# A change to a kernel

A Trainium2 kernel in raw Bass. Each change is traced through the code before it is run; then its result is given, and at the end why.

## The inputs

The reference program's inputs, by name, type and shape:

~~~text
L0_attn_x: float32 [4, 1024, 128]
L0_attn_ln1_w: float32 [128]
L0_attn_ln1_b: float32 [128]
L0_attn_in_proj_w: float32 [644, 128]
L0_attn_conv_w: float32 [384, 4]
L0_attn_conv_b: float32 [384]
L0_attn_dt_bias: float32 [4]
L0_attn_A_log: float32 [4]
L0_attn_D: float32 [4]
L0_attn_norm_w: float32 [256]
L0_attn_out_proj_w: float32 [128, 256]
L0_attn_ln2_w: float32 [128]
L0_attn_ln2_b: float32 [128]
L0_attn_mlp_w1: float32 [512, 128]
L0_attn_mlp_b1: float32 [512]
L0_attn_mlp_w2: float32 [128, 512]
L0_attn_mlp_b2: float32 [128]
L0_ffn_Wg: float32 [8, 128]
L0_ffn_W1: float32 [8, 512, 128]
L0_ffn_b1: float32 [8, 512]
L0_ffn_Wo: float32 [128, 256]
L0_ffn_bo: float32 [128]
L0_c: float32 [4, 128]
L0_wmod: float32 [128, 768]
~~~

## The kernel

This version passes the check below. Parts that the changes do not touch are left out, as marked.

~~~python
from contextlib import ExitStack
import concourse.bass as bass
from concourse import mybir
F32 = mybir.dt.float32
F32R = mybir.dt.float32r
ALU = mybir.AluOpType
ACT = mybir.ActivationFunctionType
AX = mybir.AxisListType
P = 128
LN_EPS = 1e-5
TOPK_EPS = 1e-9
PAD = -3.0e38
TAKEN = 3.0e38
ATANH = (13, 11, 9, 7, 5, 3)
DT_STEPS = 8 + len(ATANH)
GATE_STEPS = 9
GATE_EXP = 3
EVENTS = """
x_loaded xa_stats xa_mv xa_var xa_rstd xa_norm xa_scaled h_ready xr_loaded h_kept
h_stats h_mv h_var h_rstd n1_ready n1T_ps u_ready uhi_ready ulo_ready
dt_ps dt_chain dt_exp a_ready xbc_ps xbc_read conv_tap halo_saved z_ps z_silu xs_silu bc_silu
xtm_ps xdt_ready btm_ps btm_ready cum_ps ecs_ready g_ps gm_ready
# ... lines 23 to 27 left out
x4_stats x4_mv x4_var x4_rstd n4_ready n4T_ps w_ready whi_ready wlo_ready
logit_ps logit_ready gate_chain ex_ready comb_ready combT_ps combT_hi combT_lo
kept combB_ps combB_ready ab_ps tanh_ready aw_ready g_ready acc_added
wo_ps o_bias o_scaled o_ready stored
""".split()
SETUP = "loads silu_c_ready silu_rows_ready mod_ps mod_read masks_filled masks_made split_hi vector_ready scalar_ready gpsimd_ready A_exp setup_chain".split()
N_LOADS = 24
def bcast(ap, where, shape):
    return ap.unsqueeze(where).to_broadcast(shape)
def build(nc, d, out):
    B, T, D = d["x"].shape
    NT = T // P
    E = d["moe_b1"].shape[1]
    DI = d["out_projT"].shape[0]
    NH = d["A_log"].shape[0]
    HD = DI // NH
    NS = (d["conv_w"].shape[1] * P - DI) // 2
    MH = d["mlp_w1T"].shape[1]
    MQ = MH // P
    H2 = d["moe_woT"].shape[0]
    HK = H2 // P
    CB = d["conv_w"].shape[1]
    TAPS = d["conv_w"].shape[2]
    HALO = TAPS - 1
    NU = E * HK
    DP = d["in_projT"].shape[1]
    ZX = DP - NH
    W4 = B * P
    assert D == P and B == 4 and NH == 4 and E == 8 and CB == 3 and HK == 2
    with ExitStack() as ctx:
        def sb(name, shape, dt=F32):
            return ctx.enter_context(nc.sbuf_tensor(name, shape, dt))
# ... lines 60 to 73 left out
        after = sb("after", [P, P])
# ... lines 75 to 93 left out
        H = sb("H", [NS, B, DI]); Hd = sb("Hd", [NS, B, DI])
# ... lines 95 to 98 left out
        NP_ = E + 6
# ... lines 100 to 115 left out
        ring = [ctx.enter_context(nc.psum_tensor(f"ring{i}", [P, W4], F32)) for i in range(3)]
        ab = [ctx.enter_context(nc.psum_tensor(f"ab{i}", [P, W4], F32)) for i in range(4)]
        cbps = ctx.enter_context(nc.psum_tensor("cbps", [P, W4], F32))
        S = {e: ctx.enter_context(nc.semaphore(e)) for e in SETUP + EVENTS}
        block = ctx.enter_context(nc.Block())
        uses = {
            "xtm0": (2, "xdt_ready", 2, 1), "xtm1": (2, "xdt_ready", 2, 2), "btm": (2, "btm_ready", 1, 1),
            "cum": (2, "ecs_ready", 1, 1), "g": (2, "gm_ready", 1, 1),
            "n2T": (1, "v_ready", 1, 1), "seg0": (2, "L_ready", 4, 1), "seg1": (2, "L_ready", 4, 2),
            "int0": (2, "yt_ready", 2, 1), "n1T": (3, "u_ready", 1, 1), "intra0": (2, "yi_read", 2, 1),
            "seg2": (2, "L_ready", 4, 3), "seg3": (2, "L_ready", 4, 4),
            "dt": (3, "dt_chain", DT_STEPS, 1), "int1": (2, "yt_ready", 2, 2),
            "xbc0": (3, "xbc_read", CB, 1), "xbc1": (3, "xbc_read", CB, 2), "xbc2": (3, "xbc_read", CB, 3),
            "intra1": (2, "yi_read", 2, 2),
            "hid0": (1, "gelu_ready", 4, 1), "hid1": (1, "gelu_ready", 4, 2), "hid2": (1, "gelu_ready", 4, 3),
            "hid3": (1, "gelu_ready", 4, 4), "st0": (2, "H_ready", 2, 1), "st1": (2, "H_ready", 2, 2),
            "mlp": (1, "x3_ready", 1, 1), "yzT0": (2, "yzT_ready", 2, 1), "yzT1": (2, "yzT_ready", 2, 2),
            "op": (2, "x2_ready", 1, 1), "z0": (3, "z_silu", 2, 1), "z1": (3, "z_silu", 2, 2),
            "n4T": (1, "w_ready", 1, 1), "logit": (1, "logit_ready", 1, 1), "combT": (1, "combT_lo", 1, 1),
            "out": (0, "o_bias", 1, 1), "spare": None,
        }
        order = list(uses)
        assert len(order) % 3 == 0
        slot = lambda name: ring[order.index(name) % 3]
# ... lines 140 to 152 left out
        bt = lambda b: slice(b * P, (b + 1) * P)
# ... lines 154 to 156 left out
        def wait_before(eng, *waits):
            waits = [(sem, value if isinstance(value, int) else eng.to_reg(value)) for sem, value in waits]
            eng.wait_ge(S["vector_ready"], 1)
            for sem, value in waits:
                eng.wait_ge(sem, value)
        def x_tile(t, n):
            return t[:, bass.ds(n * P, P), :].rearrange("b t d -> t b d")
        def run_bodies(eng, body):
            def live(t):
                return "".join(c for c, ahead in zip("ECMA", range(4)) if 0 <= t + ahead < NT)
            for t in range(-3, 1):
                body(t, live(t))
            with eng.Fori(1, NT - 4) as t:
                body(t, "ECMA")
            for t in range(NT - 4, NT):
                body(t, live(t))
        @block.sync
        def _(sp):
            loads = [
# ... lines 176 to 183 left out
                (b2row[:, :], d["mlp_b2"].unsqueeze(0).to_broadcast([P, D])),
                (wg[:, :], d["gateT"]), (wexp[:, :], d["moe_w1T"]), (b1e[:, :, :], d["moe_b1"]),
                (wo[:, :, :], d["moe_woT"].rearrange("(k p) n -> p k n", p=P)),
                (borow[:, :], d["moe_bo"].unsqueeze(0).to_broadcast([P, D])),
            ]
            assert len(loads) == N_LOADS
            for dst, src in loads:
                sp.dma_start(dst, src).then_inc(S["loads"], 16)
            def load_x(n):
                sp.wait_ge(S["xa_norm"], n)
                sp.dma_start(xt[:, :, :], x_tile(d["x"], n)).then_inc(S["x_loaded"], 16)
            def load_residual(n):
                sp.wait_ge(S["x4_ready"], n)
                sp.dma_start(xr[:, :, :], x_tile(d["x"], n)).then_inc(S["xr_loaded"], 16)
            def store(n):
                sp.wait_ge(S["o_ready"], n + 1)
                sp.dma_start(x_tile(out, n), o[:, :, :]).then_inc(S["stored"], 16)
            def body(t, live):
                if "C" in live:
                    load_residual(t + 1)
                if "A" in live:
                    if not isinstance(t, int) or t + 4 < NT:
                        load_x(t + 4)
                if "E" in live:
                    store(t)
            load_x(0)
            run_bodies(sp, body)
            sp.wait_ge(S["stored"], 16 * NT)
        @block.tensor
        def _(pe):
            def split3(o, ahi, alo, bhi, blo, start=True):
                pe.matmul(o, ahi, bhi, start=start, stop=False, skip_group_check=True)
                pe.matmul(o, ahi, blo, start=False, stop=False, skip_group_check=True)
                return pe.matmul(o, alo, bhi, start=False, stop=True, skip_group_check=True)
            def ring_free(name, n):
                reader = ring_reader(name, n)
                if reader is not None:
                    pe.wait_ge(*reader)
            def setup():
                pe.wait_ge(S["silu_rows_ready"], 1)
                for b in range(B):
                    for part, (c0, cols) in enumerate(((0, 3 * D), (5 * D, D))):
                        k = 2 * b + part
                        if k >= 3:
                            pe.wait_ge(S["mod_read"], k - 2)
                        pe.matmul(ring[k % 3][:, 0:cols], silu_row[:, b, :], wmod[:, c0:c0 + cols],
                                  start=True, stop=True).then_inc(S["mod_ps"], 1)
                pe.wait_ge(S["mod_read"], 2 * B - 2)
                for j in range(2):
                    m = pe.matmul(ring[2 * B % 3][:, j * B:(j + 1) * B], wmod[:, (3 + j) * D:(4 + j) * D], silu_c[:, :],
                                  start=(j == 0), stop=True, skip_group_check=True)
                m.then_inc(S["mod_ps"], 1)
                pe.wait_ge(S["mod_read"], 2 * B + 1)
                pe.wait_ge(S["gpsimd_ready"], 1)
                pe.wait_ge(S["scalar_ready"], 1)
                pe.wait_ge(S["vector_ready"], 1)
            def transposes(name, src):
                for b in range(B):
                    m = pe.transpose(slot(name)[:, bt(b)], src[:, b, :], ident[:, :])
                return m
            def stage_C(n, s):
                if s == 2:
                    ring_free("n2T", n)
                    pe.wait_ge(S["n2_ready"], n + 1)
                    transposes("n2T", x2).then_inc(S["n2T_ps"], 1)
                if s == 8:
                    pe.wait_ge(S["vhi_ready"], n + 1)
                    pe.wait_ge(S["vlo_ready"], n + 1)
                if s in (8, 9):
                    for q in (0, 1) if s == 8 else (2, 3):
                        ring_free(f"hid{q}", n)
                        cols = slice(q * P, (q + 1) * P)
                        split3(slot(f"hid{q}")[:, :], w1m_hi[:, cols], w1m_lo[:, cols], v_hi[:, :], v_lo[:, :])\
                            .then_inc(S["hid_ps"], 1)
                if s == 10:
                    ring_free("mlp", n)
                    pe.wait_ge(S["gelu_ready"], 4 * n + 4)
                    for b in range(B):
                        for q in range(MQ):
                            m = pe.matmul(slot("mlp")[:, bt(b)], gl[:, q, bt(b)], w2m[:, q, :],
                                          start=(b == 0 and q == 0), stop=(q == MQ - 1), skip_group_check=True)
                    m.then_inc(S["mlp_ps"], 1)
                if s == 13:
                    ring_free("n4T", n)
                    pe.wait_ge(S["n4_ready"], n + 1)
                    transposes("n4T", nrm4).then_inc(S["n4T_ps"], 1)
                if s == 14:
                    ring_free("logit", n)
                    pe.wait_ge(S["w_ready"], n + 1)
                    for b in range(B):
                        m = pe.matmul(slot("logit")[:, b * E:(b + 1) * E], w[:, bt(b)], wg[:, :], start=(b == 0), stop=True,
# ... lines 275 to 282 left out
            def stage_M(n, s):
                if s == 0:
# ... lines 285 to 292 left out
                    reader = ring_reader("btm", n)
                    wait_before(pe, (S["bc_silu"], n + 1), *([reader] if reader else []))
                    for b in range(B):
                        m = pe.transpose(slot("btm")[:, b * NS:(b + 1) * NS], Bc[:, bt(b)], ident[0:NS, 0:NS])
                    m.then_inc(S["btm_ps"], 1)
                    pe.wait_ge(S["a_ready"], n + 1)
                    ring_free("cum", n)
                    av = a[:, :, :].rearrange("p b h -> p (b h)")
                    for k, mask in enumerate((upto, after, ones)):
                        m = pe.matmul(slot("cum")[:, k * B * NH:(k + 1) * B * NH], mask[:, :], av, start=(k == 0),
                                      stop=True, skip_group_check=True)
                    m.then_inc(S["cum_ps"], 1)
                if s == 1:
                    ring_free("g", n)
                    for b in range(B):
                        m = pe.matmul(slot("g")[:, bt(b)], Bc[:, bt(b)], Cc[:, bt(b)], start=(b == 0), stop=True,
                                      skip_group_check=True)
                    m.then_inc(S["g_ps"], 1)
                if s in (2, 5):
                    pair = s // 3
                    for q in range(2):
# ... lines 314 to 367 left out
                                          start=(b == 0 and j == 0), stop=(j == 1), skip_group_check=True)
                    m.then_inc(S["op_ps"], 1)
            def stage_A(n, s):
                if s == 3:
                    ring_free("n1T", n)
                    pe.wait_ge(S["n1_ready"], n + 1)
                    transposes("n1T", nrm).then_inc(S["n1T_ps"], 1)
                if s == 5:
                    ring_free("dt", n)
                    pe.wait_ge(S["u_ready"], n + 1)
                    for b in range(B):
                        m = pe.matmul(slot("dt")[:, b * NH:(b + 1) * NH], u[:, bt(b)], wdt[:, :],
                                      start=(b == 0), stop=True, skip_group_check=True)
                    m.then_inc(S["dt_ps"], 1)
                if s == 6:
                    pe.wait_ge(S["ulo_ready"], n + 1)
                    for j in range(CB):
                        ring_free(f"xbc{j}", n)
# ... lines 386 to 395 left out
            def expert_unit(n, un):
                e, k = divmod(un, HK)
                if un == 0:
                    pe.wait_ge(S["whi_ready"], n + 1)
                    pe.wait_ge(S["wlo_ready"], n + 1)
                pe.wait_ge(S["tanh_ready"], NU * n + max(un - 1, 0))
                pe.wait_ge(S["aw_ready"], NU * n + max(un - 1, 0))
                for half in range(2):
                    c0 = e * 2 * H2 + half * H2 + k * P
                    m = split3(ab[2 * (un % 2) + half][:, :], wexp_hi[:, c0:c0 + P], wexp_lo[:, c0:c0 + P],
                               w_hi[:, :], w_lo[:, :])
                m.then_inc(S["ab_ps"], 1)
                if k == 0:
                    if e == 0:
                        pe.wait_ge(S["combT_hi"], n + 1)
                        pe.wait_ge(S["combT_lo"], n + 1)
                    pe.wait_ge(S["combB_ready"], E * n + e)
                    pe.matmul(cbps[:, :], pick_r[:, e, :], combT[:, :], start=True, stop=True).then_inc(S["combB_ps"], 1)
            def expert_out(n):
                pe.wait_ge(S["acc_added"], (NU - HK) * n + NU - HK)
                ring_free("out", n)
                for b in range(B):
                    for k in range(HK):
                        m = pe.matmul(slot("out")[:, bt(b)], acc[:, k, bt(b)], wo[:, k, :], start=(b == 0 and k == 0),
                                      stop=(k == 1), skip_group_check=True)
                m.then_inc(S["wo_ps"], 1)
            def body(t, live):
                for s in range(NU + 1):
                    if "C" in live:
                        stage_C(t + 1, s)
                    if "M" in live:
                        stage_M(t + 2, s)
                    if "A" in live:
                        stage_A(t + 3, s)
                    if "E" in live and s < NU:
                        expert_unit(t, s)
                if "E" in live:
                    expert_out(t)
            setup()
            run_bodies(pe, body)
        @block.scalar
        def _(act):
            f = act.activation
            def setup():
                act.wait_ge(S["loads"], 16 * N_LOADS)
                f(silu_c[:, :], cT[:, :], ACT.Silu).then_inc(S["silu_c_ready"], 1)
                f(wp_hi[:, :], wp[:, 0:ZX], ACT.Copy).then_inc(S["split_hi"], 1)
                f(w1m_hi[:, :], w1m[:, :], ACT.Copy).then_inc(S["split_hi"], 1)
                f(wexp_hi[:, :], wexp[:, :], ACT.Copy).then_inc(S["split_hi"], 1)
                f(A_neg[:, :], A_row[:, :], ACT.Exp).then_inc(S["A_exp"], 1)
                act.wait_ge(S["split_hi"], 3)
                f(b1e_half[:, :, :], b1e[:, :, :], ACT.Copy, scale=0.5).then_inc(S["scalar_ready"], 1)
                act.wait_ge(S["scalar_ready"], 1)
                act.wait_ge(S["gpsimd_ready"], 1)
                act.wait_ge(S["vector_ready"], 1)
            def stage_C(n, s):
# ... lines 452 to 455 left out
                    act.wait_ge(S["v_ready"], n + 1)
                    act.wait_ge(S["hid_ps"], 4 * n)
                    f(v_hi[:, :], v[:, :], ACT.Copy).then_inc(S["vhi_ready"], 1)
                if s in (8, 9):
                    if s == 8:
                        act.wait_ge(S["mlp_ps"], n)
                    for q in (0, 1) if s == 8 else (2, 3):
                        act.wait_ge(S["hid_ps"], 4 * n + q + 1)
                        f(gl[:, q, :], slot(f"hid{q}")[:, :], ACT.Gelu, bias=b1m[:, q:q + 1]).then_inc(S["gelu_ready"], 1)
                if s == 13:
                    act.wait_ge(S["n4T_ps"], n + 1)
                    act.wait_ge(S["wlo_ready"], n)
                    act.wait_ge(S["logit_ps"], n)
                    for b in range(B):
                        m = f(w[:, bt(b)], slot("n4T")[:, bt(b)], ACT.Identity, bias=sbT[:, b:b + 1], scale=cb1T[:, b:b + 1])
                    m.then_inc(S["w_ready"], 1)
                if s == 15:
                    act.wait_ge(S["gate_chain"], GATE_STEPS * n + GATE_EXP)
                    f(ex[:, :, :], exs[:, :, :], ACT.Exp).then_inc(S["ex_ready"], 1)
                if s == 16:
                    act.wait_ge(S["w_ready"], n + 1)
                    act.wait_ge(S["ab_ps"], NU * n)
                    f(w_hi[:, :], w[:, :], ACT.Copy).then_inc(S["whi_ready"], 1)
# ... lines 479 to 481 left out
            def stage_M(n, s):
# ... lines 483 to 504 left out
                if s == 10:
# ... lines 506 to 510 left out
                    for j in range(DI // P):
                        act.wait_ge(S["yzT_ps"], 2 * n + j + 1)
                        f(yzT[:, j, :], slot(f"yzT{j}")[:, :], ACT.Copy).then_inc(S["yzT_ready"], 1)
            def stage_A(n, s):
                if s == 3:
                    act.wait_ge(S["n1T_ps"], n + 1)
                    act.wait_ge(S["ulo_ready"], n)
                    act.wait_ge(S["dt_ps"], n)
                    f(u[:, :], slot("n1T")[:, :], ACT.Identity, bias=ln1b[:, 0:1], scale=ln1w[:, 0:1]).then_inc(S["u_ready"], 1)
                    act.wait_ge(S["u_ready"], n + 1)
                    act.wait_ge(S["z_ps"], 2 * n)
                    f(u_hi[:, :], u[:, :], ACT.Copy).then_inc(S["uhi_ready"], 1)
                if s == 6:
                    act.wait_ge(S["halo_saved"], n)
                    for j in range(CB):
                        act.wait_ge(S["xbc_ps"], CB * n + j + 1)
# ... lines 527 to 544 left out
                if s == 13:
                    act.wait_ge(S["dt_chain"], DT_STEPS * n + 2)
                    f(ew[:, :, :], nab[:, :, :], ACT.Exp).then_inc(S["dt_exp"], 1)
            def expert_unit(n, un):
                e, k = divmod(un, HK)
                if un == 0:
                    act.wait_ge(S["x4_ready"], n + 1)
                    act.wait_ge(S["comb_ready"], n + 1)
                    act.wait_ge(S["o_ready"], n)
                    act.wait_ge(S["o_bias"], n)
                    f(x4k[:, :, :], x4[:, :, :], ACT.Copy)
                    f(csumk[:, :], csum[:, :], ACT.Copy).then_inc(S["kept"], 1)
                if k == 0:
                    act.wait_ge(S["combB_ps"], E * n + e + 1)
                    act.wait_ge(S["aw_ready"], NU * n + HK * max(e - 1, 0))
                    f(combB[:, e % 2, :], cbps[:, :], ACT.Copy).then_inc(S["combB_ready"], 1)
                act.wait_ge(S["ab_ps"], NU * n + un + 1)
                act.wait_ge(S["g_ready"], NU * n + max(un - 1, 0))
                f(tg[:, un % 2, :], ab[2 * (un % 2) + 1][:, :], ACT.Tanh, bias=b1e_half[:, e, HK + k:HK + k + 1], scale=0.5)\
                    .then_inc(S["tanh_ready"], 1)
            def body(t, live):
                for s in range(NU + 1):
                    if "C" in live:
                        stage_C(t + 1, s)
                    if "M" in live:
                        stage_M(t + 2, s)
                    if "A" in live:
                        stage_A(t + 3, s)
                    if "E" in live and s < NU:
                        expert_unit(t, s)
# ... lines 575 to 577 left out
        def _(dve):
# ... lines 579 to 624 left out
            def ln_stats(src, which, mv, n, stats_done, mv_done):
                for b in range(B):
                    m = dve.bn_stats(stats[:, which, b, :], src[:, b, :])
                m.then_inc(stats_done, 1)
                wait_before(dve, (stats_done, n + 1))
                for b in range(B):
                    m = dve.bn_aggr(mv[:, b, :], stats[:, which, b, :])
                m.then_inc(mv_done, 1)
            def ln_norm(dst, src, mv, r):
                for b in range(B):
                    m = ts(dst[:, b, :], src[:, b, :], mv[:, b, 0:1], r[:, b:b + 1], ALU.subtract, ALU.mult)
                return m
            def softplus_and_a(n):
# ... lines 638 to 656 left out
                dve.wait_ge(S["xdt_ready"], 2 * n)
                tt(dt[:, :, :], pl[:, :, :], relu[:, :, :], ALU.add).then_inc(S["dt_chain"], 1)
                dve.wait_ge(S["dt_chain"], at + 2)
                dve.wait_ge(S["m1a_ready"], 4 * n)
                dve.wait_ge(S["cum_ps"], n)
                tt(a[:, :, :], dt[:, :, :], bcast(A_neg[:, :], 1, [P, B, NH]), ALU.mult).then_inc(S["a_ready"], 1)
            def gate(n):
                base = GATE_STEPS * n
                wait_before(dve, (S["logit_ready"], n + 1))
                for b in range(B):
                    m = dve.max(mx[:, b, :], lg[:, b, 0:E])
                m.then_inc(S["gate_chain"], 1)
                dve.wait_ge(S["gate_chain"], base + 1)
                dve.tensor_copy(top[:, :, 0:2], mx[:, :, 0:2]).then_inc(S["gate_chain"], 1)
                tt(exs[:, :, :], lg[:, :, 0:E], mx[:, :, 0:1].to_broadcast([P, B, E]), ALU.subtract).then_inc(S["gate_chain"], 1)
                wait_before(dve, (S["gate_chain"], base + 3))
                for b in range(B):
                    m = dve.match_replace(rep[:, b, :], top[:, b, :], lg[:, b, :], TAKEN)
                m.then_inc(S["gate_chain"], 1)
                dve.wait_ge(S["ex_ready"], n + 1)
                dve.tensor_reduce(Z[:, :], ex[:, :, :], AX.X, ALU.add).then_inc(S["gate_chain"], 1)
                dve.wait_ge(S["gate_chain"], base + 5)
                stt(sel[:, :, :], rep[:, :, 0:E], TAKEN / 2, ex[:, :, :], ALU.is_gt, ALU.mult).then_inc(S["gate_chain"], 1)
                dve.wait_ge(S["gate_chain"], base + 6)
                dve.tensor_reduce(dsum[:, :], sel[:, :, :], AX.X, ALU.add).then_inc(S["gate_chain"], 1)
                dve.wait_ge(S["gate_chain"], base + 7)
                stt(deps[:, :], Z[:, :], TOPK_EPS, dsum[:, :], ALU.mult, ALU.add).then_inc(S["gate_chain"], 1)
# ... lines 684 to 691 left out
            def stage_C(n, s):
# ... lines 693 to 699 left out
                    dve.wait_ge(S["vhi_ready"], n + 1)
                    dve.wait_ge(S["hid_ps"], 4 * n)
                    tt(v_lo[:, :], v[:, :], v_hi[:, :].bitcast(F32), ALU.subtract).then_inc(S["vlo_ready"], 1)
                if s == 10:
                    dve.wait_ge(S["mlp_ps"], n + 1)
                    dve.wait_ge(S["x2b_ready"], n + 1)
                    dve.wait_ge(S["x4_ready"], n)
                    tt(x3[:, :, :], tok4(slot("mlp")), x2b[:, :, :], ALU.add).then_inc(S["x3_ready"], 1)
                if s == 12:
                    dve.wait_ge(S["x4_ready"], n + 1)
                    ln_stats(x4, 3, mv4, n, S["x4_stats"], S["x4_mv"])
                if s == 13:
                    dve.wait_ge(S["x4_rstd"], n + 1)
                    dve.wait_ge(S["n4T_ps"], n)
                    ln_norm(nrm4, x4, mv4, r4).then_inc(S["n4_ready"], 1)
                if s == 15:
                    dve.wait_ge(S["logit_ps"], n + 1)
                    dve.tensor_copy(lg[:, :, 0:E], slot("logit")[:, 0:B * E].rearrange("p (b e) -> p b e", b=B))\
                        .then_inc(S["logit_ready"], 1)
                    gate(n)
                if s == 16:
                    dve.wait_ge(S["whi_ready"], n + 1)
                    dve.wait_ge(S["ab_ps"], NU * n)
# ... lines 723 to 783 left out
            def stage_A(n, s):
                if s == 0:
                    dve.wait_ge(S["x_loaded"], 16 * (n + 1))
                    ln_stats(xt, 0, mva, n, S["xa_stats"], S["xa_mv"])
                if s == 2:
                    dve.wait_ge(S["h_ready"], n + 1)
                    ln_stats(h, 1, mvh, n, S["h_stats"], S["h_mv"])
                if s == 3:
                    dve.wait_ge(S["h_rstd"], n + 1)
                    dve.wait_ge(S["n1T_ps"], n)
                    ln_norm(nrm, h, mvh, rh).then_inc(S["n1_ready"], 1)
                if s == 4:
                    dve.wait_ge(S["uhi_ready"], n + 1)
                    dve.wait_ge(S["z_ps"], 2 * n)
                    tt(u_lo[:, :], u[:, :], u_hi[:, :].bitcast(F32), ALU.subtract).then_inc(S["ulo_ready"], 1)
                if s == 5:
                    dve.wait_ge(S["dt_ps"], n + 1)
                    tt(dtv[:, :, :], slot("dt")[:, 0:B * NH].rearrange("p (b h) -> p b h", b=B),
                       bcast(dtb[:, :], 1, [P, B, NH]), ALU.add).then_inc(S["dt_chain"], 1)
                    dve.wait_ge(S["dt_chain"], DT_STEPS * n + 1)
                    ts(relu[:, :, :], dtv[:, :, :], 0.0, None, ALU.max)
                    stt(nab[:, :, :], dtv[:, :, :], -1.0, dtv[:, :, :], ALU.mult, ALU.min).then_inc(S["dt_chain"], 1)
                if s in (7, 8, 9):
                    j = s - 7
                    dve.wait_ge(S["xbc_read"], CB * n + j + 1)
                    for k in range(HALO):
                        if k > 0:
# ... lines 811 to 815 left out
            def expert_unit(n, un):
                e, k = divmod(un, HK)
                dve.wait_ge(S["ab_ps"], NU * n + un + 1)
                dve.wait_ge(S["combB_ready"], E * n + e + 1)
                dve.wait_ge(S["g_ready"], NU * n + max(un - 1, 0))
                stt(aw[:, un % 2, :], ab[2 * (un % 2)][:, :], b1e[:, e, k:k + 1], combB[:, e % 2, :], ALU.add, ALU.mult)\
                    .then_inc(S["aw_ready"], 1)
            def expert_gate(n, un):
# ... lines 824 to 829 left out
                else:
                    dve.wait_ge(S["acc_added"], (NU - HK) * n + max(un - 5, 0))
                    dst = gg[:, un % 4, :]
                stt(dst, tg[:, un % 2, :], 1.0, aw[:, un % 2, :], ALU.add, ALU.mult).then_inc(S["g_ready"], 1)
            def expert_out(n):
                dve.wait_ge(S["wo_ps"], n + 1)
                dve.wait_ge(S["kept"], n + 1)
                dve.wait_ge(S["stored"], 16 * n)
                for b in range(B):
                    m = stt(o[:, b, :], borow[:, :], csumk[:, b:b + 1], slot("out")[:, bt(b)], ALU.mult, ALU.add)
                m.then_inc(S["o_bias"], 1)
            def body(t, live):
                for s in range(NU + 1):
                    if "C" in live:
                        stage_C(t + 1, s)
                    if "M" in live:
                        stage_M(t + 2, s)
                    if "A" in live:
                        stage_A(t + 3, s)
                    if "E" in live:
                        if s < NU:
                            expert_unit(t, s)
                        if s > 0:
                            expert_gate(t, s - 1)
                if "E" in live:
                    expert_out(t)
            setup()
            run_bodies(dve, body)
        @block.gpsimd
        def _(pool):
# ... lines 860 to 879 left out
            def rstd(dst, which, var, scale, eps, var_done, rstd_done, n):
                ts(var_e[:, which, :], var, scale, eps, ALU.mult, ALU.add).then_inc(var_done, 1)
                pool.wait_ge(var_done, n + 1)
                tt(dst[:, :], var_e[:, which, :], minus_half[:, :], ALU.pow).then_inc(rstd_done, 1)
            def stage_C(n, s):
                if s == 0:
                    pool.wait_ge(S["x3_ready"], n)
                    pool.wait_ge(S["x2_ready"], n + 1)
                    tt(x2b[:, :, :], x2[:, :, :], bcast(b2row[:, :], 1, [P, B, D]), ALU.add).then_inc(S["x2b_ready"], 1)
                    wait_before(pool, (S["x2_mv"], n + 1))
                    rstd(r2, 2, mv2[:, :, 1], 1.0, LN_EPS, S["x2_var"], S["x2_rstd"], n)
                if s == 10:
                    pool.wait_ge(S["x3_ready"], n + 1)
                    tt(x3[:, :, :], x3[:, :, :], ga[:, :, :], ALU.mult).then_inc(S["x3_scaled"], 1)
                    pool.wait_ge(S["x3_scaled"], n + 1)
                    pool.wait_ge(S["xr_loaded"], 16 * (n + 1))
                    pool.wait_ge(S["kept"], n)
                    pool.wait_ge(S["n4_ready"], n)
                    tt(x4[:, :, :], x3[:, :, :], xr[:, :, :], ALU.add).then_inc(S["x4_ready"], 1)
                if s == 12:
                    wait_before(pool, (S["x4_mv"], n + 1))
                    rstd(r4, 3, mv4[:, :, 1], 1.0, LN_EPS, S["x4_var"], S["x4_rstd"], n)
            def stage_M(n, s):
# ... lines 903 to 927 left out
            def stage_A(n, s):
# ... lines 929 to 936 left out
                    tt(h[:, :, :], h[:, :, :], ca1[:, :, :], ALU.mult).then_inc(S["xa_scaled"], 1)
                    pool.wait_ge(S["xa_scaled"], n + 1)
                    tt(h[:, :, :], h[:, :, :], sa[:, :, :], ALU.add).then_inc(S["h_ready"], 1)
                if s == 2:
                    wait_before(pool, (S["h_mv"], n + 1))
                    rstd(rh, 1, mvh[:, :, 1], 1.0, LN_EPS, S["h_var"], S["h_rstd"], n)
                if s == 10:
                    wait_before(pool, (S["conv_tap"], CB * HALO * (n + 1)))
                    pool.tensor_copy(xbc[:, :, :, 0:HALO], xbc[:, :, :, P:P + HALO]).then_inc(S["halo_saved"], 1)
            def expert_add(n, un):
                e, k = divmod(un, HK)
                if e == 0:
                    return
                pool.wait_ge(S["g_ready"], NU * n + un + 1)
                pool.wait_ge(S["acc_added"], (NU - HK) * n + max(un - 3, 0))
                tt(acc[:, k, :], acc[:, k, :], gg[:, un % 4, :], ALU.add).then_inc(S["acc_added"], 1)
            def expert_out(n):
                pool.wait_ge(S["o_bias"], n + 1)
                tt(o[:, :, :], o[:, :, :], gb[:, :, :], ALU.mult).then_inc(S["o_scaled"], 1)
                pool.wait_ge(S["o_scaled"], n + 1)
                pool.wait_ge(S["kept"], n + 1)
                tt(o[:, :, :], o[:, :, :], x4k[:, :, :], ALU.add).then_inc(S["o_ready"], 1)
            def body(t, live):
                for s in range(NU + 1):
                    if "C" in live:
                        stage_C(t + 1, s)
                    if "M" in live:
                        stage_M(t + 2, s)
                    if "A" in live:
                        stage_A(t + 3, s)
                    if "E" in live and s > 0:
                        expert_add(t, s - 1)
                if "E" in live:
                    expert_out(t)
            setup()
            run_bodies(pool, body)
def kernel(**inputs):
# ... lines 974 to 976 left out
    def per_partition(v, rows=1):
        return np.moveaxis(v.reshape(v.shape[:-1] + (rows, P)), -1, 0)
    L = {k: np.asarray(v) for k, v in inputs.items()}
# ... lines 980 to 997 left out
    d = {k: nc.dram_tensor("in_" + k, v.shape, mybir.dt.from_np(v.dtype), kind="ExternalInput").ap() for k, v in arrays.items()}
    out = nc.dram_tensor("out", arrays["x"].shape, F32, kind="ExternalOutput").ap()
# ... lines 1000 to 1003 left out
~~~

## The check

Each version is built for the chip and then run in the instruction-level simulator with its race detector on. The run must end, and the outputs must be finite and agree with the reference within bounds. A version can fail by a data race, a semaphore race, a deadlock, NaN or inf, wrong values, a read of memory that it has not written, or a refusal by the build. The simulator fills memory that was never written with NaN and refuses most reads of bytes that still belong to an earlier tile.

## Change 1, to the kernel above

~~~diff
--- before.py
+++ after.py
@@ -28,10 +28,10 @@
 x4_stats x4_mv x4_var x4_rstd n4_ready n4T_ps w_ready whi_ready wlo_ready
 logit_ps logit_ready gate_chain ex_ready comb_ready combT_ps combT_hi combT_lo
 kept combB_ps combB_ready ab_ps tanh_ready aw_ready g_ready acc_added
-wo_ps o_bias o_scaled o_ready stored
+wo_ps o_bias o_scaled o_ready o_free
 """.split()
 SETUP = "loads silu_c_ready silu_rows_ready mod_ps mod_read masks_filled masks_made split_hi vector_ready scalar_ready gpsimd_ready A_exp setup_chain".split()
-N_LOADS = 24
+N_LOADS = 23
 def bcast(ap, where, shape):
     return ap.unsqueeze(where).to_broadcast(shape)
 def build(nc, d, out):
@@ -120,19 +120,18 @@
         block = ctx.enter_context(nc.Block())
         uses = {
             "xtm0": (2, "xdt_ready", 2, 1), "xtm1": (2, "xdt_ready", 2, 2), "btm": (2, "btm_ready", 1, 1),
-            "cum": (2, "ecs_ready", 1, 1), "g": (2, "gm_ready", 1, 1),
+            "out": (-1, "o_bias", 1, 1), "g": (2, "gm_ready", 1, 1), "cum": (2, "ecs_ready", 1, 1),
             "n2T": (1, "v_ready", 1, 1), "seg0": (2, "L_ready", 4, 1), "seg1": (2, "L_ready", 4, 2),
-            "int0": (2, "yt_ready", 2, 1), "n1T": (3, "u_ready", 1, 1), "intra0": (2, "yi_read", 2, 1),
-            "seg2": (2, "L_ready", 4, 3), "seg3": (2, "L_ready", 4, 4),
-            "dt": (3, "dt_chain", DT_STEPS, 1), "int1": (2, "yt_ready", 2, 2),
+            "int0": (2, "yt_ready", 2, 1), "intra0": (2, "yi_read", 2, 1),
+            "seg2": (2, "L_ready", 4, 3), "seg3": (2, "L_ready", 4, 4), "n1T": (3, "u_ready", 1, 1),
+            "hid0": (1, "gelu_ready", 4, 1), "hid1": (1, "gelu_ready", 4, 2), "int1": (2, "yt_ready", 2, 2),
+            "hid2": (1, "gelu_ready", 4, 3), "hid3": (1, "gelu_ready", 4, 4), "intra1": (2, "yi_read", 2, 2),
+            "dt": (3, "dt_chain", DT_STEPS, 1), "mlp": (1, "x3_ready", 1, 1),
             "xbc0": (3, "xbc_read", CB, 1), "xbc1": (3, "xbc_read", CB, 2), "xbc2": (3, "xbc_read", CB, 3),
-            "intra1": (2, "yi_read", 2, 2),
-            "hid0": (1, "gelu_ready", 4, 1), "hid1": (1, "gelu_ready", 4, 2), "hid2": (1, "gelu_ready", 4, 3),
-            "hid3": (1, "gelu_ready", 4, 4), "st0": (2, "H_ready", 2, 1), "st1": (2, "H_ready", 2, 2),
-            "mlp": (1, "x3_ready", 1, 1), "yzT0": (2, "yzT_ready", 2, 1), "yzT1": (2, "yzT_ready", 2, 2),
-            "op": (2, "x2_ready", 1, 1), "z0": (3, "z_silu", 2, 1), "z1": (3, "z_silu", 2, 2),
-            "n4T": (1, "w_ready", 1, 1), "logit": (1, "logit_ready", 1, 1), "combT": (1, "combT_lo", 1, 1),
-            "out": (0, "o_bias", 1, 1), "spare": None,
+            "st0": (2, "H_ready", 2, 1), "st1": (2, "H_ready", 2, 2),
+            "yzT0": (2, "yzT_ready", 2, 1), "yzT1": (2, "yzT_ready", 2, 2), "op": (2, "x2_ready", 1, 1),
+            "n4T": (1, "w_ready", 1, 1), "z0": (3, "z_silu", 2, 1), "z1": (3, "z_silu", 2, 2),
+            "logit": (1, "logit_ready", 1, 1), "combT": (1, "combT_lo", 1, 1), "spare": None,
         }
         order = list(uses)
         assert len(order) % 3 == 0
@@ -163,12 +162,12 @@
             return t[:, bass.ds(n * P, P), :].rearrange("b t d -> t b d")
         def run_bodies(eng, body):
             def live(t):
-                return "".join(c for c, ahead in zip("ECMA", range(4)) if 0 <= t + ahead < NT)
+                return "".join(c for c, ahead in zip("OECMA", range(-1, 4)) if 0 <= t + ahead < NT)
             for t in range(-3, 1):
                 body(t, live(t))
             with eng.Fori(1, NT - 4) as t:
-                body(t, "ECMA")
-            for t in range(NT - 4, NT):
+                body(t, "OECMA")
+            for t in range(NT - 4, NT + 1):
                 body(t, live(t))
         @block.sync
         def _(sp):
@@ -184,11 +183,11 @@
                 (b2row[:, :], d["mlp_b2"].unsqueeze(0).to_broadcast([P, D])),
                 (wg[:, :], d["gateT"]), (wexp[:, :], d["moe_w1T"]), (b1e[:, :, :], d["moe_b1"]),
                 (wo[:, :, :], d["moe_woT"].rearrange("(k p) n -> p k n", p=P)),
-                (borow[:, :], d["moe_bo"].unsqueeze(0).to_broadcast([P, D])),
             ]
             assert len(loads) == N_LOADS
             for dst, src in loads:
                 sp.dma_start(dst, src).then_inc(S["loads"], 16)
+            sp.dma_start(borow[:, :], d["moe_bo"].unsqueeze(0).to_broadcast([P, D])).then_inc(S["o_free"], 16)
             def load_x(n):
                 sp.wait_ge(S["xa_norm"], n)
                 sp.dma_start(xt[:, :, :], x_tile(d["x"], n)).then_inc(S["x_loaded"], 16)
@@ -197,18 +196,17 @@
                 sp.dma_start(xr[:, :, :], x_tile(d["x"], n)).then_inc(S["xr_loaded"], 16)
             def store(n):
                 sp.wait_ge(S["o_ready"], n + 1)
-                sp.dma_start(x_tile(out, n), o[:, :, :]).then_inc(S["stored"], 16)
+                sp.dma_start(x_tile(out, n), o[:, :, :]).then_inc(S["o_free"], 16)
             def body(t, live):
                 if "C" in live:
                     load_residual(t + 1)
-                if "A" in live:
-                    if not isinstance(t, int) or t + 4 < NT:
-                        load_x(t + 4)
-                if "E" in live:
-                    store(t)
+                if "O" in live:
+                    store(t - 1)
+                if "A" in live and (not isinstance(t, int) or t + 4 < NT):
+                    load_x(t + 4)
             load_x(0)
             run_bodies(sp, body)
-            sp.wait_ge(S["stored"], 16 * NT)
+            sp.wait_ge(S["o_free"], 16 * (NT + 1))
         @block.tensor
         def _(pe):
             def split3(o, ahi, alo, bhi, blo, start=True):
@@ -246,16 +244,16 @@
                     ring_free("n2T", n)
                     pe.wait_ge(S["n2_ready"], n + 1)
                     transposes("n2T", x2).then_inc(S["n2T_ps"], 1)
-                if s == 8:
+                if s == 6:
                     pe.wait_ge(S["vhi_ready"], n + 1)
                     pe.wait_ge(S["vlo_ready"], n + 1)
-                if s in (8, 9):
-                    for q in (0, 1) if s == 8 else (2, 3):
+                if s in (6, 7):
+                    for q in (0, 1) if s == 6 else (2, 3):
                         ring_free(f"hid{q}", n)
                         cols = slice(q * P, (q + 1) * P)
                         split3(slot(f"hid{q}")[:, :], w1m_hi[:, cols], w1m_lo[:, cols], v_hi[:, :], v_lo[:, :])\
                             .then_inc(S["hid_ps"], 1)
-                if s == 10:
+                if s == 8:
                     ring_free("mlp", n)
                     pe.wait_ge(S["gelu_ready"], 4 * n + 4)
                     for b in range(B):
@@ -263,11 +261,11 @@
                             m = pe.matmul(slot("mlp")[:, bt(b)], gl[:, q, bt(b)], w2m[:, q, :],
                                           start=(b == 0 and q == 0), stop=(q == MQ - 1), skip_group_check=True)
                     m.then_inc(S["mlp_ps"], 1)
-                if s == 13:
+                if s == 12:
                     ring_free("n4T", n)
                     pe.wait_ge(S["n4_ready"], n + 1)
                     transposes("n4T", nrm4).then_inc(S["n4T_ps"], 1)
-                if s == 14:
+                if s == 13:
                     ring_free("logit", n)
                     pe.wait_ge(S["w_ready"], n + 1)
                     for b in range(B):
@@ -295,6 +293,12 @@
                     for b in range(B):
                         m = pe.transpose(slot("btm")[:, b * NS:(b + 1) * NS], Bc[:, bt(b)], ident[0:NS, 0:NS])
                     m.then_inc(S["btm_ps"], 1)
+                if s == 1:
+                    ring_free("g", n)
+                    for b in range(B):
+                        m = pe.matmul(slot("g")[:, bt(b)], Bc[:, bt(b)], Cc[:, bt(b)], start=(b == 0), stop=True,
+                                      skip_group_check=True)
+                    m.then_inc(S["g_ps"], 1)
                     pe.wait_ge(S["a_ready"], n + 1)
                     ring_free("cum", n)
                     av = a[:, :, :].rearrange("p b h -> p (b h)")
@@ -302,12 +306,6 @@
                         m = pe.matmul(slot("cum")[:, k * B * NH:(k + 1) * B * NH], mask[:, :], av, start=(k == 0),
                                       stop=True, skip_group_check=True)
                     m.then_inc(S["cum_ps"], 1)
-                if s == 1:
-                    ring_free("g", n)
-                    for b in range(B):
-                        m = pe.matmul(slot("g")[:, bt(b)], Bc[:, bt(b)], Cc[:, bt(b)], start=(b == 0), stop=True,
-                                      skip_group_check=True)
-                    m.then_inc(S["g_ps"], 1)
                 if s in (2, 5):
                     pair = s // 3
                     for q in range(2):
@@ -368,18 +366,18 @@
                                           start=(b == 0 and j == 0), stop=(j == 1), skip_group_check=True)
                     m.then_inc(S["op_ps"], 1)
             def stage_A(n, s):
-                if s == 3:
+                if s == 5:
                     ring_free("n1T", n)
                     pe.wait_ge(S["n1_ready"], n + 1)
                     transposes("n1T", nrm).then_inc(S["n1T_ps"], 1)
-                if s == 5:
+                if s == 7:
                     ring_free("dt", n)
                     pe.wait_ge(S["u_ready"], n + 1)
                     for b in range(B):
                         m = pe.matmul(slot("dt")[:, b * NH:(b + 1) * NH], u[:, bt(b)], wdt[:, :],
                                       start=(b == 0), stop=True, skip_group_check=True)
                     m.then_inc(S["dt_ps"], 1)
-                if s == 6:
+                if s == 8:
                     pe.wait_ge(S["ulo_ready"], n + 1)
                     for j in range(CB):
                         ring_free(f"xbc{j}", n)
@@ -421,6 +419,8 @@
                 m.then_inc(S["wo_ps"], 1)
             def body(t, live):
                 for s in range(NU + 1):
+                    if "O" in live and s == 1:
+                        expert_out(t - 1)
                     if "C" in live:
                         stage_C(t + 1, s)
                     if "M" in live:
@@ -429,8 +429,6 @@
                         stage_A(t + 3, s)
                     if "E" in live and s < NU:
                         expert_unit(t, s)
-                if "E" in live:
-                    expert_out(t)
             setup()
             run_bodies(pe, body)
         @block.scalar
@@ -456,20 +454,20 @@
                     act.wait_ge(S["v_ready"], n + 1)
                     act.wait_ge(S["hid_ps"], 4 * n)
                     f(v_hi[:, :], v[:, :], ACT.Copy).then_inc(S["vhi_ready"], 1)
-                if s in (8, 9):
-                    if s == 8:
+                if s in (6, 7):
+                    if s == 6:
                         act.wait_ge(S["mlp_ps"], n)
-                    for q in (0, 1) if s == 8 else (2, 3):
+                    for q in (0, 1) if s == 6 else (2, 3):
                         act.wait_ge(S["hid_ps"], 4 * n + q + 1)
                         f(gl[:, q, :], slot(f"hid{q}")[:, :], ACT.Gelu, bias=b1m[:, q:q + 1]).then_inc(S["gelu_ready"], 1)
-                if s == 13:
+                if s == 12:
                     act.wait_ge(S["n4T_ps"], n + 1)
                     act.wait_ge(S["wlo_ready"], n)
                     act.wait_ge(S["logit_ps"], n)
                     for b in range(B):
                         m = f(w[:, bt(b)], slot("n4T")[:, bt(b)], ACT.Identity, bias=sbT[:, b:b + 1], scale=cb1T[:, b:b + 1])
                     m.then_inc(S["w_ready"], 1)
-                if s == 15:
+                if s == 14:
                     act.wait_ge(S["gate_chain"], GATE_STEPS * n + GATE_EXP)
                     f(ex[:, :, :], exs[:, :, :], ACT.Exp).then_inc(S["ex_ready"], 1)
                 if s == 16:
@@ -512,7 +510,7 @@
                         act.wait_ge(S["yzT_ps"], 2 * n + j + 1)
                         f(yzT[:, j, :], slot(f"yzT{j}")[:, :], ACT.Copy).then_inc(S["yzT_ready"], 1)
             def stage_A(n, s):
-                if s == 3:
+                if s == 5:
                     act.wait_ge(S["n1T_ps"], n + 1)
                     act.wait_ge(S["ulo_ready"], n)
                     act.wait_ge(S["dt_ps"], n)
@@ -520,7 +518,7 @@
                     act.wait_ge(S["u_ready"], n + 1)
                     act.wait_ge(S["z_ps"], 2 * n)
                     f(u_hi[:, :], u[:, :], ACT.Copy).then_inc(S["uhi_ready"], 1)
-                if s == 6:
+                if s == 8:
                     act.wait_ge(S["halo_saved"], n)
                     for j in range(CB):
                         act.wait_ge(S["xbc_ps"], CB * n + j + 1)
@@ -547,7 +545,7 @@
                     f(ew[:, :, :], nab[:, :, :], ACT.Exp).then_inc(S["dt_exp"], 1)
             def expert_unit(n, un):
                 e, k = divmod(un, HK)
-                if un == 0:
+                if un == 3:
                     act.wait_ge(S["x4_ready"], n + 1)
                     act.wait_ge(S["comb_ready"], n + 1)
                     act.wait_ge(S["o_ready"], n)
@@ -660,7 +658,7 @@
                 dve.wait_ge(S["m1a_ready"], 4 * n)
                 dve.wait_ge(S["cum_ps"], n)
                 tt(a[:, :, :], dt[:, :, :], bcast(A_neg[:, :], 1, [P, B, NH]), ALU.mult).then_inc(S["a_ready"], 1)
-            def gate(n):
+            def gate_choice(n):
                 base = GATE_STEPS * n
                 wait_before(dve, (S["logit_ready"], n + 1))
                 for b in range(B):
@@ -673,7 +671,10 @@
                 for b in range(B):
                     m = dve.match_replace(rep[:, b, :], top[:, b, :], lg[:, b, :], TAKEN)
                 m.then_inc(S["gate_chain"], 1)
+            def gate_weights(n):
+                base = GATE_STEPS * n
                 dve.wait_ge(S["ex_ready"], n + 1)
+                dve.wait_ge(S["gate_chain"], base + 4)
                 dve.tensor_reduce(Z[:, :], ex[:, :, :], AX.X, ALU.add).then_inc(S["gate_chain"], 1)
                 dve.wait_ge(S["gate_chain"], base + 5)
                 stt(sel[:, :, :], rep[:, :, 0:E], TAKEN / 2, ex[:, :, :], ALU.is_gt, ALU.mult).then_inc(S["gate_chain"], 1)
@@ -700,23 +701,25 @@
                     dve.wait_ge(S["vhi_ready"], n + 1)
                     dve.wait_ge(S["hid_ps"], 4 * n)
                     tt(v_lo[:, :], v[:, :], v_hi[:, :].bitcast(F32), ALU.subtract).then_inc(S["vlo_ready"], 1)
-                if s == 10:
+                if s == 9:
                     dve.wait_ge(S["mlp_ps"], n + 1)
                     dve.wait_ge(S["x2b_ready"], n + 1)
                     dve.wait_ge(S["x4_ready"], n)
                     tt(x3[:, :, :], tok4(slot("mlp")), x2b[:, :, :], ALU.add).then_inc(S["x3_ready"], 1)
-                if s == 12:
+                if s == 10:
                     dve.wait_ge(S["x4_ready"], n + 1)
                     ln_stats(x4, 3, mv4, n, S["x4_stats"], S["x4_mv"])
-                if s == 13:
+                if s == 11:
                     dve.wait_ge(S["x4_rstd"], n + 1)
                     dve.wait_ge(S["n4T_ps"], n)
                     ln_norm(nrm4, x4, mv4, r4).then_inc(S["n4_ready"], 1)
-                if s == 15:
+                if s == 14:
                     dve.wait_ge(S["logit_ps"], n + 1)
                     dve.tensor_copy(lg[:, :, 0:E], slot("logit")[:, 0:B * E].rearrange("p (b e) -> p b e", b=B))\
                         .then_inc(S["logit_ready"], 1)
-                    gate(n)
+                    gate_choice(n)
+                if s == 15:
+                    gate_weights(n)
                 if s == 16:
                     dve.wait_ge(S["whi_ready"], n + 1)
                     dve.wait_ge(S["ab_ps"], NU * n)
@@ -785,26 +788,26 @@
                 if s == 0:
                     dve.wait_ge(S["x_loaded"], 16 * (n + 1))
                     ln_stats(xt, 0, mva, n, S["xa_stats"], S["xa_mv"])
-                if s == 2:
+                if s == 3:
                     dve.wait_ge(S["h_ready"], n + 1)
                     ln_stats(h, 1, mvh, n, S["h_stats"], S["h_mv"])
-                if s == 3:
+                if s == 4:
                     dve.wait_ge(S["h_rstd"], n + 1)
                     dve.wait_ge(S["n1T_ps"], n)
                     ln_norm(nrm, h, mvh, rh).then_inc(S["n1_ready"], 1)
-                if s == 4:
+                if s == 6:
                     dve.wait_ge(S["uhi_ready"], n + 1)
                     dve.wait_ge(S["z_ps"], 2 * n)
                     tt(u_lo[:, :], u[:, :], u_hi[:, :].bitcast(F32), ALU.subtract).then_inc(S["ulo_ready"], 1)
-                if s == 5:
+                if s == 7:
                     dve.wait_ge(S["dt_ps"], n + 1)
                     tt(dtv[:, :, :], slot("dt")[:, 0:B * NH].rearrange("p (b h) -> p b h", b=B),
                        bcast(dtb[:, :], 1, [P, B, NH]), ALU.add).then_inc(S["dt_chain"], 1)
                     dve.wait_ge(S["dt_chain"], DT_STEPS * n + 1)
                     ts(relu[:, :, :], dtv[:, :, :], 0.0, None, ALU.max)
                     stt(nab[:, :, :], dtv[:, :, :], -1.0, dtv[:, :, :], ALU.mult, ALU.min).then_inc(S["dt_chain"], 1)
-                if s in (7, 8, 9):
-                    j = s - 7
+                if s in (9, 10, 11):
+                    j = s - 9
                     dve.wait_ge(S["xbc_read"], CB * n + j + 1)
                     for k in range(HALO):
                         if k > 0:
@@ -834,12 +837,14 @@
             def expert_out(n):
                 dve.wait_ge(S["wo_ps"], n + 1)
                 dve.wait_ge(S["kept"], n + 1)
-                dve.wait_ge(S["stored"], 16 * n)
+                dve.wait_ge(S["o_free"], 16 * (n + 1))
                 for b in range(B):
                     m = stt(o[:, b, :], borow[:, :], csumk[:, b:b + 1], slot("out")[:, bt(b)], ALU.mult, ALU.add)
                 m.then_inc(S["o_bias"], 1)
             def body(t, live):
                 for s in range(NU + 1):
+                    if "O" in live and s == 1:
+                        expert_out(t - 1)
                     if "C" in live:
                         stage_C(t + 1, s)
                     if "M" in live:
@@ -851,8 +856,6 @@
                             expert_unit(t, s)
                         if s > 0:
                             expert_gate(t, s - 1)
-                if "E" in live:
-                    expert_out(t)
             setup()
             run_bodies(dve, body)
         @block.gpsimd
@@ -888,7 +891,7 @@
                     tt(x2b[:, :, :], x2[:, :, :], bcast(b2row[:, :], 1, [P, B, D]), ALU.add).then_inc(S["x2b_ready"], 1)
                     wait_before(pool, (S["x2_mv"], n + 1))
                     rstd(r2, 2, mv2[:, :, 1], 1.0, LN_EPS, S["x2_var"], S["x2_rstd"], n)
-                if s == 10:
+                if s == 9:
                     pool.wait_ge(S["x3_ready"], n + 1)
                     tt(x3[:, :, :], x3[:, :, :], ga[:, :, :], ALU.mult).then_inc(S["x3_scaled"], 1)
                     pool.wait_ge(S["x3_scaled"], n + 1)
@@ -896,7 +899,7 @@
                     pool.wait_ge(S["kept"], n)
                     pool.wait_ge(S["n4_ready"], n)
                     tt(x4[:, :, :], x3[:, :, :], xr[:, :, :], ALU.add).then_inc(S["x4_ready"], 1)
-                if s == 12:
+                if s == 10:
                     wait_before(pool, (S["x4_mv"], n + 1))
                     rstd(r4, 3, mv4[:, :, 1], 1.0, LN_EPS, S["x4_var"], S["x4_rstd"], n)
             def stage_M(n, s):
@@ -937,10 +940,10 @@
                     tt(h[:, :, :], h[:, :, :], ca1[:, :, :], ALU.mult).then_inc(S["xa_scaled"], 1)
                     pool.wait_ge(S["xa_scaled"], n + 1)
                     tt(h[:, :, :], h[:, :, :], sa[:, :, :], ALU.add).then_inc(S["h_ready"], 1)
-                if s == 2:
+                if s == 3:
                     wait_before(pool, (S["h_mv"], n + 1))
                     rstd(rh, 1, mvh[:, :, 1], 1.0, LN_EPS, S["h_var"], S["h_rstd"], n)
-                if s == 10:
+                if s == 12:
                     wait_before(pool, (S["conv_tap"], CB * HALO * (n + 1)))
                     pool.tensor_copy(xbc[:, :, :, 0:HALO], xbc[:, :, :, P:P + HALO]).then_inc(S["halo_saved"], 1)
             def expert_add(n, un):
@@ -958,6 +961,8 @@
                 tt(o[:, :, :], o[:, :, :], x4k[:, :, :], ALU.add).then_inc(S["o_ready"], 1)
             def body(t, live):
                 for s in range(NU + 1):
+                    if "O" in live and s == 2:
+                        expert_out(t - 1)
                     if "C" in live:
                         stage_C(t + 1, s)
                     if "M" in live:
@@ -966,8 +971,6 @@
                         stage_A(t + 3, s)
                     if "E" in live and s > 0:
                         expert_add(t, s - 1)
-                if "E" in live:
-                    expert_out(t)
             setup()
             run_bodies(pool, body)
 def kernel(**inputs):
~~~

### Trace

1. Diff, hunk by hunk.
 - EVENTS: `stored` becomes `o_free`; `N_LOADS` 24 to 23.
 - `uses`: new order of the ring names; "out" moves from lag 0 to lag -1. Touches the three PSUM ring banks.
 - `run_bodies`: adds letter "O" (tile t-1) and one more trip, t = NT.
 - sync: `borow` load leaves the list and counts on `o_free`; the store counts there too and moves to tile t-1.
 - tensor: hid to s 6 and 7, mlp to 8, n4T to 12, logit to 13; g ahead of cum at s 1; n1T to 5, dt to 7, xbc to 8; `expert_out(t - 1)` at s 1.
 - scalar: Gelu to 6 and 7, w to 12, Exp to 14, u to 5, xbc reads to 8; x4k/csumk copies from unit 0 to unit 3.
 - vector: gate split in two (s 14, 15); x3 to 9, x4 statistics to 10, nrm4 to 11; stage A parts to 3, 4, 6, 7, 9-11; `o_free` wait; `expert_out(t - 1)` at s 1.
 - gpsimd: x3 scale and x4 to 9, r4 to 10, rh to 3, halo to 12; `expert_out(t - 1)` at s 2.

2. `o_free`. Can the `borow` load and a store fill the count together? The vector engine waits `dve.wait_ge(S["o_free"], 16 * (n + 1))`: 16 for tile 0, which only the borow DMA can supply. The first store waits for `o_ready` 1, which follows that wait through `o_bias`. For tile 1 the value 32 needs store 0 complete. Each DMA is thus finished before the next starts, so the Trainium skill's DMA warning about two transfers in flight sharing a semaphore is not met. The final wait `16 * (NT + 1)` is one borow plus NT stores. `loads` has one entry fewer and the assert compares it with 23. Closed.

3. `kept` at unit 3. Does the output of tile t-1 still see its own x4k? At trip t the scalar engine waits `o_ready` ≥ t and `o_bias` ≥ t before it overwrites x4k and csumk; these counts mean tiles 0..t-1 are output. Those increments come from gpsimd s 2 and vector s 1 of the same trip. The x4 rewrite for tile t+1, gpsimd s 9, waits `kept` ≥ t+1, which unit 3 of trip t gives. The csum rewrite lies in omitted lines.

4. acc. The PE's `expert_out(t - 1)` at s 1 waits `acc_added` ≥ 14t, all adds of tile t-1. The vector engine runs `expert_out(t - 1)`, with its `wo_ps` wait, before `expert_gate(t, 0)` in the same s = 1. Tile t's first acc write therefore follows the matmuls' completion.

5. Gate split. `gate_weights` waits `gate_chain` ≥ base + 4, so rep is complete; ex comes from scalar s 14 after chain value base + 3, produced by vector s 14. No circle there.

6. Ring indices, counted by hand: xtm0 0, xtm1 1, btm 2, out 3, g 4, cum 5, n2T 6, seg0 7, seg1 8, int0 9, intra0 10, seg2 11, seg3 12, n1T 13, hid0 14, hid1 15, int1 16, hid2 17, hid3 18, intra1 19, dt 20, mlp 21, xbc0 22, xbc1 23, xbc2 24, st0 25, st1 26, yzT0 27, yzT1 28, op 29, n4T 30, z0 31, z1 32, logit 33, combT 34, spare 35. That is 36, divisible by 3. The body of `ring_reader` is left out; the names and counts in `uses` give each bank's reader.

7. Does each bank's earlier reader come soon enough for the next writer? At s 7, dt (slot 2) follows hid2 (17), read by scalar s 7. At s 8, mlp (slot 0) follows hid3 (18), also scalar s 7. xbc0 follows intra1, whose reader is in omitted lines. xbc1 (23) follows dt (20), read by vector s 7. xbc2 has 24 % 3 = 0 and follows mlp, 21 % 3 = 0. Same bank, same trip: mlp is issued by PE stage C at s 8 and xbc2 by PE stage A at s 8. The reader of mlp is `"mlp": (1, "x3_ready", 1, 1)`.

8. Who gives that `x3_ready`, and when? The vector engine: `if s == 9:` waits `mlp_ps` and then does `tt(x3[:, :, :], tok4(slot("mlp")), ...)` with the increment. Before reaching s 9, its body at s 8 runs `expert_unit(t, 8)`, which waits `dve.wait_ge(S["ab_ps"], NU * n + un + 1)`, i.e. 16t + 9.

9. Who gives `ab_ps` 16t + 9? The PE's `expert_unit(t, 8)`. In the PE's body at s 8 the order is stage_C (mlp), stage_M, stage_A (xbc0, xbc1, xbc2), then `expert_unit(t, s)`. The PE must pass `ring_free("xbc2", n)` first.

10. Numbers at t = 0, the first trip with E, C, M and A all live (tiles 0, 1, 2, 3). At s 8 the PE issues mlp for tile 1, then xbc2 for tile 3 must wait for `x3_ready` ≥ 2. Trip -1 gave value 1 only. The vector engine at s 8 waits for `ab_ps` ≥ 9; PE units 0 to 7 have given 8. Units are strictly in program order on both engines, and each wait stands in the in-order stream ahead of the other's increment.

11. Can any other engine break the circle? `x3_ready` is incremented only by that vector line, `ab_ps` only by the PE's `expert_unit`. gpsimd at s 9 waits for `x3_ready` itself; scalar at s 8 waits for `xbc_ps` of j = 2. None helps. At t = -1, A and C live without E, the vector engine has no `ab_ps` wait and proceeds to s 9, so the circle first shows at t = 0.

12. Is it the same in the order before the change? There mlp (index 25) was issued at s 10, with x3 also at vector s 10 in stage C, ahead of the `ab_ps` wait of unit 10. The successor in its bank was op (28). The moved x3 at s 9 behind an mlp at s 8, with xbc2 next in the bank, makes the circle new.

13. Remaining places. `g` before `cum` in the PE matches `uses`. In trip NT only O is live; "out" then needs acc only, and its bank's last reader, logit of trip NT-2, lies far upstream of those adds. hid0 after seg2 depends on `L_ready` in omitted lines and is not judged.

14. Weighing: the circle of steps 7 to 10 holds on every schedule. Were the omitted `ring_reader` not to make xbc2 wait, xbc2 would overwrite the mlp bank unread, a race; but its use for every ring name points to the wait. The forecast is that the run stops in trip 0 with the PE waiting for `x3_ready` and the vector engine for `ab_ps`.

Verdict before the run: it deadlocks (chance of passing: 3 in 100).

### Result

The version deadlocked.

~~~text
DeadlockException: Deadlock detected!
simulate(): machine quiescent with 13 timeline(s) still parked — deadlock:
  Core 0: PE waits for DVE, DVE waits for PE.
  The program has branches, so an instruction said to be still to come may never run.
  Core 0: PE is stuck at I-787 (Matmult, kernel.py:213): x3_ready (Sem185) is 1 and must be >= 2. DVE I-4344 (TensorTensor, kernel.py:708) would add 1, but comes 5 instructions after I-4335, where DVE is stuck; 4 more instructions would add to it.
  Core 0: DVE is stuck at I-4335 (EventSemaphore, just before kernel.py:824): ab_ps (Sem208) is 8 and must be >= 9. PE I-797 (Matmult, kernel.py:215) would add 1, but comes 9 instructions after I-787, where PE is stuck; 87 more instructions would add to it.
  Core 0: ACT is stuck at I-2787 (Activation, kernel.py:526): xbc_ps (Sem136) is 11 and must be >= 12. PE I-789 (Matmult, kernel.py:215) would add 1, but comes 2 instructions after I-787, where PE is stuck; 6 more instructions would add to it.
  Core 0: SP is stuck at I-6859 (FusedRegOps, just 
~~~

## Trying a fix

Steps 7 to 10 found it: PE I-787 (xbc2) has x3_ready 1 and needs 2; DVE I-4335 has ab_ps 8 and needs 9. The repair must place x3 ahead of DVE unit 8; s 8 suffices, since mlp already precedes xbc2. The message's SP line is cut.

~~~diff
--- before.py
+++ after.py
@@ -702,5 +702,5 @@
                     dve.wait_ge(S["hid_ps"], 4 * n)
                     tt(v_lo[:, :], v[:, :], v_hi[:, :].bitcast(F32), ALU.subtract).then_inc(S["vlo_ready"], 1)
-                if s == 9:
+                if s == 8:
                     dve.wait_ge(S["mlp_ps"], n + 1)
                     dve.wait_ge(S["x2b_ready"], n + 1)
~~~

At s 8 the vector engine needs mlp_ps, whose matmuls need only the Gelu results of scalar s 6 and s 7, so x3_ready comes before unit 8 and xbc2 can start. The x2b_ready and x4_ready waits still guard x3. The risk lies beyond the stop: z1 now follows op, whose reader is left out, and the delayed output first runs in trip 1. Both look likely sound, so a pass is expected. Chance of passing: 77 in 100.

The patched version passed the check.

The pass confirms that x3 at s 8 ends the circle; the patched version was not run on a chip. The patch cures the fault and keeps every wait and the new ring order; x3 moves two stages earlier than before the change, not one. "The repair must place x3 ahead of DVE unit 8" is too strong: issuing `xbc2` after PE's unit 8, with its scalar reads moved too, would also break it. The other hunks are not proven one by one.

## Why change 1 failed

The rule comes from the code: a circle closes where each of two in-order streams has its wait ahead of the increment that the other needs. Before the change `mlp` and x3 were both at s 10, and `xbc2` followed `int1` in its bank. A chip would hang likewise, since the semaphores are real and the Trainium skill's page "Debugging Trainium Hangs" lists unsatisfiable waits as a cause (not run).

The trace in hindsight. The forecast was right, for the right cause; steps 7 to 10 decided it. Step 13 is false: "its bank's last reader, logit of trip NT-2". O is live in trip NT-1 too, so `out` of tile NT-2 uses bank 3 % 3 = 0 there, and its `o_bias` reader comes later than logit's. Step 4 takes tile t's first `acc` write from left-out lines of `expert_gate`. Steps 7 and 14 rest on the left-out `ring_reader`; the message settles that it makes `xbc2` wait for `x3_ready`. The pass of the patched version settles step 13's open `hid0` doubt for the simulator only.

To carry over. When ring entries are reordered or stages moved, take each pair of neighbours in a bank and check that the reader's engine reaches its increment before any wait that needs, directly or through other engines, work the writer's engine issues after that bank's wait.
